# A change to a kernel

A Trainium2 kernel in Tile for eight cores. Each change is traced through the code before it is run; then its result is given, and at the end why.

## The reference

~~~python
import numpy as np
import jax
import jax.numpy as jnp
def _softmax(x, axis=-1):
    return jax.nn.softmax(x, axis=axis)
def _gelu(x):
    return jax.nn.gelu(x, approximate=True)
def _silu(x):
    return jax.nn.silu(x)
def _sigmoid(x):
    return jax.nn.sigmoid(x)
def _layernorm(x, axis=-1, eps=1e-5):
    m = jnp.mean(x, axis=axis, keepdims=True)
    v = jnp.var(x, axis=axis, keepdims=True)
    return (x - m) / jnp.sqrt(v + eps)
def _scatter_add(tgt, idx, src, axis=0):
    return tgt.at[idx].add(src)
def _segment_sum(src, seg, n):
    return jax.ops.segment_sum(src, seg, n)
kernel_name = 'mk_conv_preact_d2_conv_nhwc32_3b29c3'
def setup_float32(seed: int = 0):
    np.random.seed(seed)
    _w = jnp.asarray
    def _rec_inputs():
        import jax
        import jax.numpy as jnp
        _gk = jax.random.key(0)
        x = -7.109e-05 + 0.9999 * jax.random.normal(jax.random.fold_in(_gk, 1), (8, 512, 512, 32), jnp.float32)
        return x
    x = _rec_inputs()
    def _L0_conv_setup():
        import jax, jax.numpy as jnp
        import numpy as np
        B, H, Wd, C = (8, 512, 512, 32)
        MODES = 32
        key = jax.random.key(0)
        k1, k2 = jax.random.split(key)
        x = jax.random.normal(k1, (B, H, Wd, C), dtype=jnp.float32)
        scale = (2.0 / (C + C)) ** 0.5
        W = jax.random.normal(k2, (MODES, MODES, C, C), dtype=jnp.float32) * scale
        return {'x': x, 'W': W}
    _L0_conv_all = _L0_conv_setup()
    _L0_conv_in = {k: v for k, v in _L0_conv_all.items() if k in ('W', )}
    del _L0_conv_all
    def _L1_conv_setup():
        import jax, jax.numpy as jnp
        import numpy as np
        from jax import lax
        K = 5
        PAD = K - 1
        PAD_L = PAD // 2
        PAD_R = PAD - PAD_L
        def _mvcnn_down(inputs, w, b):
            kernel = jnp.transpose(w[:, :, 0, :], (1, 0, 2))
            def conv_row(x):
                return lax.conv_general_dilated(x, kernel, window_strides=(1,), padding=[(PAD_L, PAD_R)], dimension_numbers=('NWC', 'WIO', 'NWC'))
            rows = jnp.transpose(inputs, (1, 0, 2, 3))
            def step(carry, row):
                x = row + carry
                r = jax.nn.relu(conv_row(x) + b)
                return (r, r)
            init = jnp.zeros_like(rows[0])
            _, out_rows = lax.scan(step, init, rows)
            return jnp.transpose(out_rows, (1, 0, 2, 3))
        key = jax.random.key(0)
        k1, k2 = jax.random.split(key)
        B, H, W, C = (16, 256, 256, 32)
        inputs = jax.random.normal(k1, (B, H, W, C), dtype=jnp.float32)
        w = jax.random.normal(k2, (C, K, 1, C), dtype=jnp.float32) * 0.05
        b = jnp.zeros((C,), dtype=jnp.float32)
        return {'inputs': inputs, 'w': w, 'b': b}
    _L1_conv_all = _L1_conv_setup()
    _L1_conv_in = {k: v for k, v in _L1_conv_all.items() if k in ('w', 'b', )}
    del _L1_conv_all
    return {
        "x": x,
        "L0_conv_W": _L0_conv_in["W"],
        "L1_conv_w": _L1_conv_in["w"],
        "L1_conv_b": _L1_conv_in["b"],
    }
def reference_float32(x, L0_conv_W, L1_conv_w, L1_conv_b):
    import jax
    import jax.numpy as jnp
    def _L0_conv_ref(x, W):
        import jax, jax.numpy as jnp
        import numpy as np
        B, H, Wd, C = (8, 512, 512, 32)
        MODES = 32
        modes = W.shape[0]
        h, w = (x.shape[1], x.shape[2])
        xf = jnp.fft.rfft2(x, axes=(1, 2))
        low = xf[:, :modes, :modes, :]
        out_low = jnp.einsum('bxyc,xycd->bxyd', low, W.astype(xf.dtype))
        out_f = jnp.pad(out_low, ((0, 0), (0, xf.shape[1] - modes), (0, xf.shape[2] - modes), (0, 0)))
        return jnp.fft.irfft2(out_f, s=(h, w), axes=(1, 2))
    def _L1_conv_ref(inputs, w, b):
        import jax, jax.numpy as jnp
        import numpy as np
        from jax import lax
        K = 5
        PAD = K - 1
        PAD_L = PAD // 2
        PAD_R = PAD - PAD_L
        def _mvcnn_down(inputs, w, b):
            kernel = jnp.transpose(w[:, :, 0, :], (1, 0, 2))
            def conv_row(x):
                return lax.conv_general_dilated(x, kernel, window_strides=(1,), padding=[(PAD_L, PAD_R)], dimension_numbers=('NWC', 'WIO', 'NWC'))
            rows = jnp.transpose(inputs, (1, 0, 2, 3))
            def step(carry, row):
                x = row + carry
                r = jax.nn.relu(conv_row(x) + b)
                return (r, r)
            init = jnp.zeros_like(rows[0])
            _, out_rows = lax.scan(step, init, rows)
            return jnp.transpose(out_rows, (1, 0, 2, 3))
        return _mvcnn_down(inputs, w, b)
    def _gn(v, G=16, eps=1e-5):
        B_, H_, W_, C_ = v.shape
        g = v.reshape(B_, H_, W_, G, C_ // G)
        m = jnp.mean(g, axis=(1, 2, 4), keepdims=True)
        s = jnp.var(g, axis=(1, 2, 4), keepdims=True)
        return ((g - m) / jnp.sqrt(s + eps)).reshape(v.shape)
    def _ln_c(v, eps=1e-6):
        m = jnp.mean(v, axis=-1, keepdims=True)
        s = jnp.var(v, axis=-1, keepdims=True)
        return (v - m) / jnp.sqrt(s + eps)
    def _ln_t(v, eps=1e-5):
        m = jnp.mean(v, axis=-1, keepdims=True)
        s = jnp.var(v, axis=-1, keepdims=True)
        return (v - m) / jnp.sqrt(s + eps)
    def _to_tokens(v):
        B_, H_, W_, C_ = v.shape
        return v.reshape(B_, H_ * W_, C_)
    def _from_tokens(t, like):
        return t.reshape(like.shape)
    x = x + _L0_conv_ref(_gn(x), L0_conv_W)
    x = x + _L1_conv_ref(_gn(x), L1_conv_w, L1_conv_b)
    return x
_drawn_inputs = setup_float32
def setup_float32(seed=0):
    import zlib
    import numpy as np
    out = dict(_drawn_inputs(seed))
    spreads = {'L1_conv_b': (0.0, 0.1)}
    factors = {}
    for name, (base, spread) in spreads.items():
        noise = np.random.default_rng([zlib.crc32(name.encode()), seed]).standard_normal(out[name].shape)
        drawn = base * np.exp(spread * noise) if base else spread * noise
        out[name] = jnp.asarray(drawn.astype(out[name].dtype))
    for name, factor in factors.items():
        out[name] = (out[name] * factor).astype(out[name].dtype)
    return out
def setup_inputs():
    return {k: jnp.asarray(v).astype(jnp.bfloat16) for k, v in setup_float32(0).items()}
def reference(**inputs):
    out = reference_float32(**{k: v.astype(jnp.float32) for k, v in inputs.items()})
    return jax.tree.map(lambda v: v.astype(jnp.bfloat16), out)
~~~

## The kernel

This version passes the check below.

~~~python
import numpy as np
import ml_dtypes
from concourse import mybir
import concourse.bass as bass
from concourse.libnrt import logical_to_physical_core_id, get_dma_mask_from_physical
BF = mybir.dt.bfloat16
FP = mybir.dt.float32
ALU = mybir.AluOpType
ACTF = mybir.ActivationFunctionType
ET = mybir.EngineType
H = 512
N = 512 * 512
CR = 4
NCH = H // CR
RING = 4
SLOTS = 5
ND = 8
UR = 32
TB = 16
DEPTH = 2
EPS = 1e-5
def input_shard_spec():
    return {
        "x": (("core_a", "core_b", "hbm"), None, None, None),
        "L0_conv_W": (("core_a", "core_b", "hbm"), None, None, None),
    }
def _consts():
    b16 = ml_dtypes.bfloat16
    k = np.arange(32)
    t = np.arange(512)
    ang = 2 * np.pi * ((t[:, None] * k[None, :]) % 512) / 512.0
    cos, sin = np.cos(ang), np.sin(ang)
    F = np.stack([cos, -sin], -1).reshape(4, 128, 64).transpose(1, 0, 2)
    Gre = np.stack([cos, -sin], -1)
    Gim = np.stack([sin, cos], -1)
    G = np.stack([Gre, Gim], 1).reshape(4, 128, 2, 64).transpose(1, 0, 2, 3)
    a = np.where(k == 0, 1.0, 2.0) / N
    Rt = np.concatenate([(cos * a).T, (sin * a).T], 0)
    Rt = Rt.reshape(64, 64, 2, 4).transpose(2, 0, 1, 3).reshape(128, 256)
    E = np.stack([cos, -sin], -1).reshape(512, 64).T
    E2 = np.zeros((128, 2, 512))
    E2[:64, 0] = E
    E2[64:, 1] = E
    I = np.eye(128)
    c = np.arange(128) % 32
    D = (c[:, None] == c[None, :]).astype(float)
    A = (c[:, None] // 2 == c[None, :] // 2).astype(np.float32) / (2.0 * N)
    J = np.zeros((128, 64))
    J[2 * k + 1, 2 * k] = -1.0
    J[2 * k, 2 * k + 1] = 1.0
    cb = lambda v: np.ascontiguousarray(v.reshape(v.shape[0], -1)).astype(b16)
    return cb(I), cb(E2), np.concatenate([cb(F), cb(G), cb(D), cb(J)], 1), cb(Rt), A
def kernel(tc, ins, outs):
    nc = tc.nc
    x, W, cw, cbias = ins["x"], ins["L0_conv_W"], ins["L1_conv_w"], ins["L1_conv_b"]
    out = outs[0]
    PE, ACT, DVE, SP, g = nc.tensor, nc.scalar, nc.vector, nc.sync, nc.gpsimd
    ost = nc.alloc_sbuf_tensor("ost", [128, RING, 512], BF)
    rcv = [nc.alloc_sbuf_tensor(f"rcv{i}", [128, 7, 512], BF) for i in range(SLOTS)]
    ready = nc.alloc_semaphore("ready")
    sent = [nc.alloc_semaphore(f"sent{i}") for i in range(RING)]
    arrive = [nc.alloc_semaphore(f"arrive{i}") for i in range(SLOTS)]
    credit = [nc.alloc_semaphore(f"credit{i}") for i in range(SLOTS)]
    csent = nc.alloc_semaphore("csent")
    stored = nc.alloc_semaphore("stored")
    dsem = tc.alloc_semaphore("dsem", fresh=True)
    i_np, e2_np, big_np, rt_np, f32_np = _consts()
    i_d = nc.inline_tensor(i_np, "ci")
    e2_d = nc.inline_tensor(e2_np, "ce2")
    big_d = nc.inline_tensor(big_np, "cbig")
    rt_d = nc.inline_tensor(rt_np, "crt")
    f32_d = nc.inline_tensor(f32_np, "cf32")
    import contextlib
    with contextlib.ExitStack() as st:
        cpool = st.enter_context(tc.sbuf_pool(name="const", bufs=1))
        xpool = st.enter_context(tc.sbuf_pool(name="x", bufs=1))
        E2t = cpool.tile([128, 1024], BF, name="E2")
        E2 = E2t[:].rearrange("p (a b) -> p a b", a=2)
        I_t = cpool.tile([128, 128], BF, name="I")
        I = I_t[:]
        ones_t = cpool.tile([128, 128], BF, name="ones")
        ones = ones_t[:]
        W3 = cpool.tile([128, 3, 128], BF, name="W3")
        kapD = cpool.tile([128, 128], BF, name="kapD")
        bb = cpool.tile([128, 1], BF, name="bb")
        bf = cpool.tile([128, 1], FP, name="bf")
        sm = [cpool.tile([128, 8], FP, name=f"sm{i}") for i in range(4)]
        sct = cpool.tile([128, 24], FP, name="sct")
        sc = [sct[:, i:i + 1] for i in range(24)]
        S2 = cpool.tile([128, 128], BF, name="S2")
        hib = cpool.tile([128, 1], BF, name="hib")
        uL = [cpool.tile([128, 68 + TB], BF, name=f"uL{i}") for i in range(2)]
        uR = [cpool.tile([128, 68 + TB], BF, name=f"uR{i}") for i in range(2)]
        epool = st.enter_context(tc.sbuf_pool(name="early", bufs=1))
        xbt = [epool.tile([128, 4096], BF, name="xb0")]
        rrp = st.enter_context(tc.sbuf_pool(name="rr", bufs=2))
        ptmp = tc.sbuf_pool(name="tmpc", bufs=1)
        flat = lambda t: t.rearrange("p a b -> p (a b)")
        wmine = flat(rcv[4][:, 0:2])
        Wn = flat(rcv[4][:, 4:6])
        Ysb = flat(rcv[4][0:64, 2:4])
        XB = [flat(rcv[i][:, 2:4]).rearrange("p (a b c d) -> p a b c d", a=4, b=32, c=4) for i in (3, 1)]
        junk = rcv[3][:, 4]
        Yd = rcv[2][:, 4].rearrange("p (a b c) -> p a b c", a=8, b=32)
        Agg, diag, onesf = [rcv[2][:, i, 0:256].bitcast(FP) for i in range(3)]
        Z = flat(ost[:]).rearrange("p (r k c) -> p r k c", r=2, k=32)
        xt = {}
        xv = x[0].rearrange("(hc h) w c -> hc h (w c)", h=128)
        x0p = [xpool.tile([128, 8192], BF, name=f"x0p{i}") for i in range(2)]
        for wc in range(4):
            xt[0, wc] = x0p[wc // 2][:, (wc % 2) * 4096:(wc % 2) * 4096 + 4096]
            for hc in range(1, 4):
                xt[hc, wc] = xpool.tile([128, 4096], BF, name=f"x{hc}_{wc}")[:]
        def xblk(hc, q):
            return xt[hc, q // 32][:, (q % 32) * 128:(q % 32 + 1) * 128]
        tp_ = ptmp.__enter__()
        big = tp_.tile([128, 256], BF, name="big")[:]
        bg2 = flat(rcv[0][:, 0:2])[:, 0:big_np.shape[1] - 256]
        Rt = tp_.tile([128, 256], BF, name="Rt")
        F = big[:, 0:256].rearrange("p (a b) -> p a b", a=4)
        G = bg2[:, 0:512].rearrange("p (a r b) -> p a r b", a=4, r=2)
        DJ = rcv[0][:, 3, 0:192]
        D = DJ[:, 0:128]
        J = DJ[:, 128:192]
        wq = W3[:].rearrange("p a b -> p (a b)")[:, 0:160]
        M3 = rcv[0][:, 2, 0:384].rearrange("p (a b) -> p a b", a=3)
        short = [flat(rcv[3][:, 5:7]), flat(rcv[1][:, 0:2])]
        def load(wc, hc):
            SP.dma_start(out=xt[hc, wc], in_=xv[hc, :, wc * 4096:(wc + 1) * 4096])
        pW = tc.sbuf_pool(name="pW", bufs=1, side="right")
        pWp = pW.__enter__()
        Wsb = [pWp.tile([128, 8, 512], BF, name=f"Wsb{i}") for i in range(2)]
        pa = tc.sbuf_pool(name="pa", bufs=1)
        pap = pa.__enter__()
        SP.dma_start(out=big, in_=big_d[:, 0:256])
        def loads(wc):
            for hc in range(4):
                load(wc, hc)
            if wc == 0:
                SP.dma_start(out=bg2[:, 0:512], in_=big_d[:, 256:768])
                SP.dma_start(out=I, in_=i_d[:, :])
            if wc == 3:
                SP.dma_start(out=Agg, in_=f32_d[:, :])
                SP.dma_start(out=DJ, in_=big_d[:, 768:])
        loads(0)
        st.enter_context(tc.manual_schedule(engines={ET.Pool}))
        g.dma_start(out=Wn, in_=W[:, :, :, :].rearrange("k x c d -> (k x) (c d)"))
        for k in range(4):
            g.dma_start(out=wq[32 * k:32 * k + 32, :], in_=cw.rearrange("i k o c -> i (k o c)"))
            g.dma_start(out=bb[32 * k:32 * k + 32, :], in_=cbias.rearrange("(c o) -> c o", o=1))
        za = ACT.partition_id() >> 4
        zs = SP.partition_id() >> 4
        pid = SP.partition_id()
        st.enter_context(tc.manual_schedule(engines={ET.PE, ET.Activation, ET.DVE}))
        def grp(name, i):
            e = str(i.ins.engine)
            other = {"EngineType.Activation": "EngineType.DVE", "EngineType.DVE": "EngineType.Activation"}[e]
            tc.declare_no_dep(i.ins, group=name + other, reason="disjoint parts")
            tc.add_to_no_dep_group(name + e, i.ins)
        DVE.memset(ones, 1.0)
        for i in range(4):
            DVE.memset(sm[i][:], 0.0)
        for t in uL + uR:
            DVE.memset(t[:], 0.0)
        eps = sc[23]
        DVE.memset(eps, EPS)
        ACT.activation(sc[22], eps, ACTF.Sqrt)
        for i in (3, 1):
            DVE.memset(flat(rcv[i][:, 2:4]), 0.0)
        m3q = [lambda: DVE.memset(M3.rearrange("p a b -> p (a b)"), 0.0), lambda: DVE.tensor_copy(out=bf[:], in_=bb[:])]
        for sh in (-1, 0, 1):
            for ri in range(4):
                for ro in range(4):
                    k = 4 * sh + ri - ro + 2
                    if 0 <= k < 5:
                        m3q.append(lambda sh=sh, ri=ri, ro=ro, k=k: DVE.tensor_copy(out=M3[32 * ri:32 * ri + 32, sh + 1, 32 * ro:32 * ro + 32], in_=wq[32 * ri:32 * ri + 32, 32 * k:32 * k + 32]))
        psX = tc.psum_pool(name="psX", bufs=1)
        ppx = psX.__enter__()
        X = ppx.tile([128, 8, 64], FP, name="X")
        SS = ppx.tile([128, 2], FP, name="st")
        psA = tc.psum_pool(name="psA", bufs=1)
        pp = psA.__enter__()
        state = {"ss": True, "x": True}
        def ssmm(s):
            for j in range(8):
                PE.matmul(SS[:, 0:1], lhsT=s[:, j * 128:(j + 1) * 128], rhs=ones[:, 0:1], start=state["ss"], stop=True, skip_group_check=True)
                state["ss"] = False
        uw = pap.tile([128, 1024], BF, name="sq", bufs=4)[:, 0:512]
        DVE.memset(uw, 0.0)
        wt = pp.tile([128, 16, UR], FP, name="xtp")
        for i in range(10):
            PE.matmul(wt[:].rearrange("p a b -> p (a b)"), lhsT=ones, rhs=uw, start=True, stop=True, skip_group_check=True)
        def stage2(wc, Z, mid={}):
            PE.matmul(SS[0:32, 1:2], lhsT=Z[:, 0, 0, :], rhs=ones[:, 0:1], start=False, stop=True, skip_group_check=True)
            for gg in range(8):
                if gg in mid:
                    mid[gg]()
                for ri in range(2):
                    PE.matmul(X[:, gg, :], lhsT=Z[:, ri, 4 * gg:4 * gg + 4, :].rearrange("p a b -> p (a b)"), rhs=G[:, wc, ri, :],
                              start=state["x"], stop=True, skip_group_check=True)
                    state["x"] = False
        nvar1, s1, is1, Nm = sc[2:6]
        V1, m1 = sct[:, 0:2], sc[1]
        st1 = None
        def norm1_stats():
            nonlocal st1
            DVE.tensor_copy(out=sm[0][:, 0:1], in_=SS[:, 0:1])
            DVE.tensor_copy(out=sm[0][0:32, 1:2], in_=SS[0:32, 1:2])
            st1 = ppx.tile([128, 2], FP, name="st")
            PE.matmul(st1[:], lhsT=Agg[:], rhs=sm[0][:, 0:2], start=True, stop=True)
        xb0 = xbt[0][:].rearrange("p (r q) -> p r q", q=128)
        def xtr(bk):
            t = pp.tile([128, 16, UR], FP, name="xtp")
            for i in range(16):
                q = 16 * bk + i
                PE.matmul(t[:, i], lhsT=xblk(0, q), rhs=I[:, 0:UR], start=(i == 0), stop=True, skip_group_check=True)
            return t
        def xte(bk, t):
            ACT.copy(xb0[:, :, 16 * bk:16 * bk + 16].rearrange("p r q -> p q r"), t[:])
        xtsteps = {(1, 1): 0, (1, 2): 1, (1, 3): 2, (2, 1): 3, (2, 2): 4, (2, 3): 5, (3, 1): 6, (3, 2): 7}
        pendz, pends = None, None
        for wc in range(4):
            zt = [pp.tile([128, 8, 64], FP, name="z", bufs=5) for _ in range(4)]
            for hc in range(4):
                def zmm(c0):
                    for c in range(c0, c0 + 8):
                        PE.matmul(zt[c // 8][:, c % 8, :], lhsT=xt[hc, wc][:, c::32], rhs=F[:, hc, :], start=(hc == 0 and c % 8 == 0), stop=True, skip_group_check=True)
                last = wc == 3 and hc == 3
                def sq(qt):
                    s = pap.tile([128, 1024], BF, name="sq", bufs=4)[:] if qt < 2 else short[qt - 2]
                    src = xt[hc, wc][:, qt * 1024:(qt + 1) * 1024]
                    if qt == 1 or (qt == 3 and not last):
                        ACT.activation(s, src, ACTF.Square)
                    else:
                        DVE.tensor_tensor(out=s, in0=src, in1=src, op=ALU.mult)
                    return s
                def add(a, b):
                    DVE.tensor_tensor(out=a, in0=a, in1=b, op=ALU.add)
                if (wc, hc) in ((1, 3), (2, 1), (2, 2), (2, 3)):
                    for f in m3q[:6]:
                        f()
                    del m3q[:6]
                if wc == 0 and hc == 3:
                    DVE.transpose(out=wmine.rearrange("p (x d) -> p d x", d=32), in_=Wn.rearrange("p (c d) -> p d c", d=32))
                sqs = [sq(qt) for qt in range(4)]
                if not last:
                    add(sqs[0], sqs[2])
                    add(sqs[1], sqs[3])
                    if (wc, hc) != (3, 2):
                        g.tensor_tensor(out=sqs[0], in0=sqs[0], in1=sqs[1], op=ALU.add)
                    zmm(0)
                    zmm(8)
                    if hc == 0 and wc < 3:
                        loads(wc + 1)
                    zmm(16)
                    zmm(24)
                    if (wc, hc) in xtsteps:
                        bk = xtsteps[wc, hc]
                        xte(bk, xtr(bk))
                    if pends is not None:
                        ssmm(pends)
                    pends = sqs[0]
                    if (wc, hc) == (3, 2):
                        ssmm(sqs[0])
                        ssmm(sqs[1])
                else:
                    for c0 in range(0, 32, 8):
                        zmm(c0)
                if last:
                    def evac(b):
                        src = zt[b][:].rearrange("p c (k r) -> p r k c", r=2)
                        dst = Z[:, :, :, 8 * b:8 * b + 8]
                        if b != 2:
                            grp("Zw", ACT.copy(dst, src))
                        else:
                            grp("Zw", DVE.tensor_copy(out=dst, in_=src))
                    for b in range(4):
                        evac(b)
                    ACT.copy(Rt[0:1, 0:1], eps[0:1])
                    ACT.copy(E2t[0:1, 0:1], eps[0:1])
                    SP.dma_start(out=Rt[:], in_=rt_d[:, :])
                    SP.dma_start(out=E2t[:], in_=e2_d[:, :])
                    for s in sqs:
                        ssmm(s)
                    stage2(wc, Z, {4: norm1_stats})
                else:
                    if pendz is not None and hc == 0:
                        stage2(*pendz)
                        pendz = None
                    if hc == 3:
                        for b in range(4):
                            src = zt[b][:].rearrange("p c (k r) -> p r k c", r=2)
                            dst = Z[:, :, :, 8 * b:8 * b + 8]
                            if b % 2 == 0:
                                ACT.copy(dst, src)
                            else:
                                DVE.tensor_copy(out=dst, in_=src)
                        pendz = (wc, Z)
        with tc.collective(replica_groups=[list(range(8))], shared_outs=[t[:] for t in Wsb], sems=2) as cc:
            recv = cc.sems
            g.keepalive_nop([g.lower_ap(xt[3, 3])])
            for i in range(2):
                cc.remote_dma_broadcast_einops(Wsb[i][:], wmine[:, 512 * i:512 * i + 512], remote_sem=recv[i], repeat="R p f -> S p R f")
            for i in range(2):
                cc.wait_inc(recv[i], 16, acquire=[Wsb[i][:]])
        DVE.tensor_copy(out=V1, in_=st1[:])
        DVE.scalar_tensor_tensor(out=nvar1, in0=m1, scalar=m1, in1=V1[:, 0:1], op0=ALU.mult, op1=ALU.subtract)
        ACT.activation(is1, nvar1, ACTF.Sqrt, bias=eps, scale=-1.0)
        DVE.tensor_scalar(out=Nm, in0=m1, scalar1=float(N), scalar2=None, op0=ALU.mult)
        DVE.reciprocal(out=s1, in_=is1)
        psA.__exit__(None, None, None)
        psB = tc.psum_pool(name="psB", bufs=1)
        pp = psB.__enter__()
        def bank():
            return pp.tile([128, 512], FP, name="b", bufs=6)
        def warm(n):
            t = bank()
            for i in range(n):
                PE.matmul(t[:, 0:128], lhsT=ones, rhs=ones, start=True, stop=True, skip_group_check=True)
        warm(17)
        for hf in range(2):
            for j in range(4):
                q = slice(32 * j, 32 * j + 32)
                src = X[q, 4 * hf:4 * hf + 4].rearrange("p g (k r) -> p (g k) r", r=2)
                dst = XB[hf][q, :, :, j, :].rearrange("p g k r -> p (g k) r")
                if j % 2 == 0:
                    grp("XBw", DVE.tensor_scalar(out=dst, in0=src, scalar1=s1[q], scalar2=None, op0=ALU.mult))
                else:
                    grp("XBw", ACT.activation(dst, src, ACTF.Copy, scale=s1[q]))
            if hf == 0:
                i_ = DVE.tensor_scalar(out=XB[0][0:32, 0, 0, 0, 0:1], in0=X[0:32, 0, 0:1], scalar1=Nm[0:32], scalar2=s1[0:32], op0=ALU.subtract, op1=ALU.mult)
                tc.add_to_no_dep_group("XBwEngineType.DVE", i_.ins)
        pa.__exit__(None, None, None)
        pd = tc.sbuf_pool(name="pd", bufs=1)
        pdp = pd.__enter__()
        P = [pdp.tile([128, 8, 128], BF, name=f"P{i}") for i in range(4)]
        for t in P:
            g.memset(t[:].rearrange("p a b -> p (a b)"), 0.0)
        DVE.memset(onesf, 1.0)
        def extract(t, dst, b, eng, j, gn):
            q = slice(32 * j, 32 * j + 32)
            s = t[q].rearrange("p (g k f e) -> p g k f e", g=2, k=8, f=4)[:, :, :, j, :]
            d = dst[q, :, 16 * b:16 * b + 16].rearrange("p k (g e) -> p g k e", e=8)
            if eng == "A":
                grp(gn, ACT.copy(d, s))
            else:
                grp(gn, DVE.tensor_copy(out=d, in_=s))
        Ydf = Yd.rearrange("p k y r -> p k (y r)")
        Yx = [bank() for _ in range(4)]
        for hx in range(2):
            for hf in range(2):
                for b in range(2 * hx, 2 * hx + 2):
                    for i in range(2):
                        for kg in range(4 * hf, 4 * hf + 4):
                            gg = 2 * b + i
                            PE.matmul(Yx[b][:, i * 256 + kg * 32:i * 256 + kg * 32 + 32], lhsT=Wsb[hf][:, gg, (kg - 4 * hf) * 128:(kg - 4 * hf + 1) * 128],
                                      rhs=XB[hx][:, gg % 4, 4 * kg:4 * kg + 4].rearrange("p a b c -> p (a b c)"), start=True, stop=True, skip_group_check=True)
        for b in range(4):
            for j in range(4):
                extract(Yx[b], Ydf, b, "DADA"[j], j, "Ydw")
        pW.__exit__(None, None, None)
        pdT = tc.sbuf_pool(name="pT", bufs=1, side="right")
        pdTp = pdT.__enter__()
        T = pdTp.tile([128, 64, 128], BF, name="T")
        XDp = bank()
        for hf in range(2):
            xbv = XB[hf].rearrange("p g (k f) y r -> p k f g (y r)", f=4)
            for j in range(4):
                PE.matmul(XDp[32 * j:32 * j + 32, :].rearrange("p (k g e) -> p k g e", g=8, e=8)[:, :, 4 * hf:4 * hf + 4], lhsT=D[:, 32 * j:32 * j + 32],
                          rhs=xbv[:, :, j], start=True, stop=True, skip_group_check=True)
        Yp = [bank(), bank()]
        for kg in range(8):
            PE.matmul(Yp[kg // 4][0:64, 128 * (kg % 4):128 * (kg % 4) + 128], lhsT=Yd[:, kg].rearrange("p y r -> p (y r)"), rhs=I, start=True, stop=True, skip_group_check=True)
        Yf = Ysb
        grp("Yf", ACT.copy(Yf[:, 0:512], Yp[0][0:64]))
        y2 = Yd.rearrange("p k y r -> p (k y r)")
        xd2 = XDp[:]
        S = sm[1]
        DVE.scalar_tensor_tensor(out=S[0:32, 4:5], in0=y2[0:32, 0:1], scalar=0.5 / N, in1=y2[0:32, 0:1], op0=ALU.mult, op1=ALU.mult)
        DVE.scalar_tensor_tensor(out=S[0:32, 5:6], in0=y2[0:32, 1:2], scalar=-0.5 / N, in1=y2[0:32, 1:2], op0=ALU.mult, op1=ALU.mult)
        DVE.tensor_copy(out=S[0:32, 6:7], in_=y2[0:32, 0:1])
        grp("Yf", DVE.tensor_copy(out=Yf[:, 512:1024], in_=Yp[1][0:64]))
        DVE.scalar_tensor_tensor(out=junk, in0=y2, scalar=2.0 / N, in1=y2, op0=ALU.mult, op1=ALU.mult, accum_out=S[:, 2:3])
        DVE.scalar_tensor_tensor(out=junk[0:32, 0:64], in0=y2[0:32, 0:64], scalar=-1.5 / N, in1=y2[0:32, 0:64], op0=ALU.mult, op1=ALU.mult, accum_out=S[0:32, 3:4])
        DVE.scalar_tensor_tensor(out=junk, in0=xd2, scalar=4.0 / N, in1=y2, op0=ALU.mult, op1=ALU.mult, accum_out=S[:, 0:1])
        def hot(n):
            for i in range(n):
                PE.matmul(X[:].rearrange("p a b -> p (a b)"), lhsT=ones, rhs=E2t[:, 0:512], start=True, stop=True, skip_group_check=True)
        hot(2)
        def pstage(b):
            t = bank()
            for i in range(8):
                d = 8 * b + i
                for k in range(2):
                    PE.matmul(t[32 * k:32 * k + 32, 64 * i:64 * i + 64], lhsT=Yf[:, d::32], rhs=I[0:64, 0:64] if k % 2 == 0 else J[0:64, :],
                              start=True, stop=True, skip_group_check=True)
            ACT.copy(P[b][0:64, :, 0:64], t[0:64].rearrange("p (a b) -> p a b", b=64))
            (DVE if b < 2 else g).tensor_copy(out=P[b][64:128, :, 64:128], in_=P[b][0:64, :, 0:64])
        def tstage(b, eng):
            t = bank()
            for i in range(2):
                d = 2 * b + i
                PE.matmul(t[:, 256 * i:256 * i + 256], lhsT=P[d // 8][:, d % 8, :], rhs=Rt[:], start=True, stop=True, skip_group_check=True)
            dst = T[:].rearrange("p q (r d) -> p d (q r)", d=32)[:, 2 * b:2 * b + 2]
            src = t[:].rearrange("p (d e) -> p d e", d=2)
            if eng == "D":
                grp("Tw", DVE.tensor_copy(out=dst, in_=src))
            else:
                grp("Tw", ACT.copy(dst, src))
        def unit0(b, eng):
            t = bank()[:].rearrange("p (q r) -> p q r", r=UR)
            xs = xb0[:, :, 16 * b:16 * b + 16].rearrange("p r q -> p q r")
            if eng == "A":
                i_ = PE.matmul(t, lhsT=I, rhs=xs, start=True, stop=True, skip_group_check=True)
                for e in ("Activation", "DVE"):
                    tc.declare_no_dep(i_.ins, group="xbwEngineType." + e, reason="disjoint parts")
            for i in range(0, 16, 2):
                PE.matmul(t[:, i:i + 2], lhsT=T[:, 8 * b + i // 2, :], rhs=E2[:, :, 0:UR], start=(eng == "D" and i == 0), stop=True, skip_group_check=True)
            if eng == "A":
                grp("xbw", ACT.activation(xs, t, ACTF.Identity, bias=kap))
            else:
                grp("xbw", DVE.scalar_tensor_tensor(out=xs, in0=t, scalar=kap, in1=xs, op0=ALU.add, op1=ALU.add))
        V = sm[2]
        w1, w2, m2, var2, s2, is2, bs, nbs, kap = sc[6:15]
        X_ = mybir.AxisListType.X
        pstage(0)
        pstage(1)
        DVE.scalar_tensor_tensor(out=junk[0:32, 0:64], in0=xd2[0:32, 0:64], scalar=-2.0 / N, in1=y2[0:32, 0:64], op0=ALU.mult, op1=ALU.mult, accum_out=S[0:32, 1:2])
        hot(2)
        tstage(0, "A")
        tstage(1, "D")
        tstage(2, "A")
        tstage(3, "D")
        st2 = ppx.tile([128, 8], FP, name="st")
        PE.matmul(st2[:, 0:7], lhsT=Agg, rhs=S[:, 0:7], start=True, stop=True)
        pstage(2)
        tstage(4, "A")
        tstage(5, "D")
        DVE.tensor_reduce(out=V[:, 0:1], in_=st2[:, 0:2], axis=X_, op=ALU.add)
        DVE.tensor_reduce(out=V[:, 1:2], in_=st2[:, 2:6], axis=X_, op=ALU.add)
        DVE.tensor_copy(out=V[:, 2:3], in_=st2[:, 6:7])
        DVE.scalar_tensor_tensor(out=w1, in0=V[:, 0:1], scalar=is1, in1=nvar1, op0=ALU.mult, op1=ALU.subtract)
        DVE.scalar_tensor_tensor(out=w2, in0=V[:, 2:3], scalar=V[:, 2:3], in1=V[:, 1:2], op0=ALU.mult, op1=ALU.subtract)
        DVE.tensor_scalar(out=var2, in0=w1, scalar1=w2, scalar2=0.0, op0=ALU.subtract, op1=ALU.max)
        tstage(6, "A")
        pstage(3)
        tstage(7, "D")
        ACT.activation(is2, var2, ACTF.Sqrt, bias=eps)
        DVE.tensor_tensor(out=m2, in0=m1, in1=V[:, 2:3], op=ALU.add)
        tstage(8, "A")
        tstage(9, "D")
        g.tensor_scalar(out=diag, in0=I, scalar1=is2, scalar2=None, op0=ALU.mult)
        DVE.reciprocal(out=s2, in_=is2)
        g.tensor_tensor(out=bs, in0=bf[:], in1=is2, op=ALU.mult)
        g.tensor_tensor(out=kap, in0=bs, in1=m2, op=ALU.subtract)
        g.tensor_scalar(out=nbs, in0=bf[:], scalar1=is2, scalar2=-1.0, op0=ALU.mult, op1=ALU.mult)
        tstage(10, "A")
        tstage(11, "A")
        tstage(12, "D")
        tstage(13, "A")
        tstage(14, "D")
        tstage(15, "A")
        inv = ppx.tile([128, 128], FP, name="st")
        PE.matmul(inv[:], lhsT=onesf, rhs=diag, start=True, stop=True)
        vv = sm[3]
        DVE.tensor_scalar(out=hib[:], in0=kap, scalar1=-1.0, scalar2=None, op0=ALU.mult)
        DVE.tensor_copy(out=vv[0:32, 0:1], in_=hib[0:32])
        DVE.scalar_tensor_tensor(out=vv[32:64, 0:1], in0=kap[32:64], scalar=-1.0, in1=hib[32:64], op0=ALU.mult, op1=ALU.subtract)
        DVE.scalar_tensor_tensor(out=W3[:], in0=M3, scalar=s2, in1=inv[:].unsqueeze(1).to_broadcast([128, 3, 128]), op0=ALU.mult, op1=ALU.mult)
        g.tensor_scalar(out=kapD[:], in0=D, scalar1=vv[:, 0:1], scalar2=None, op0=ALU.mult)
        g.tensor_scalar(out=S2[:], in0=I, scalar1=s2, scalar2=None, op0=ALU.mult)
        for b in range(8):
            unit0(b, "DADDADAD"[b])
        xrow0 = xbt[0][:, 0:128]
        for t, q0, o in ((uL[0], 0, 1), (uR[0], 64 - TB, 2)):
            DVE.tensor_scalar(out=t[:, o:o + 64 + TB], in0=xrow0[:, q0:q0 + 64 + TB], scalar1=bs, scalar2=None, op0=ALU.subtract)
        def mask_for(s, d):
            m = get_dma_mask_from_physical(s, d)
            bits = [i for i in range(16) if m >> i & 1]
            k = (s * 4) % len(bits)
            return sum(1 << b for b in (bits + bits)[k:k + ND])
        with tc.tile_critical(name="comm", done={(dsem, 1): [ost[:]] + [t[:] for t in rcv]}) as section:
            g.sem_inc(dsem, 1)
            for arm in g.switch_core_id(n=128):
                rank = arm.logical % 8
                chip0 = arm.logical - rank
                def credit_out(slot):
                    for r in range(1, 8):
                        d = logical_to_physical_core_id(chip0 + r)
                        m = get_dma_mask_from_physical(arm.pa.phys, d)
                        g.remote_sem_update(remote_sem=credit[slot], local_sem=csent, pid=d % 8, routing_id=arm.pa.rid, dma_engine_mask=m & -m)
                if rank == 0:
                    for k in range(SLOTS):
                        credit_out(k)
                    for k in range(NCH - SLOTS):
                        g.wait_ge(stored, k + 1)
                        credit_out(k % SLOTS)
                    g.wait_ge(csent, NCH * 7)
                else:
                    d = logical_to_physical_core_id(chip0)
                    m = mask_for(arm.pa.phys, d)
                    for k in range(NCH):
                        g.wait_ge(ready, k + 1)
                        g.wait_ge(credit[k % SLOTS], k // SLOTS + 1)
                        g.remote_dma(rcv[k % SLOTS][:, rank - 1, :], ost[:, k % RING, :], remote_sem=arrive[k % SLOTS], local_sem=sent[k % RING],
                                     pid=d % 8, routing_id=arm.pa.rid, dma_engine_mask=m)
                    for i in range(RING):
                        g.wait_ge(sent[i], ((NCH - 1 - i) // RING + 1) * ND)
        rrs = {}
        prbank = None
        def xstore(row):
            if row < 128:
                return xbt[row // 32 % 2][:].rearrange("p (r q) -> p r q", q=128), row % 32
            return x0p[row // 64 % 2][:].rearrange("p (r q) -> p r q", q=128), row % 64
        def xchunk(k):
            t, r = xstore(4 * k)
            return t[:, r:r + 4].rearrange("p r q -> p (r q)")
        def xrow(h, q0, q1):
            t, r = xstore(h)
            return t[:, r, q0:q1]
        def produce(row0, nr):
            nw = 512 // nr
            hc, ho = row0 // 128, row0 % 128
            fs, evs = [], []
            for q0 in range(0, 128, nw):
                cell = {}
                def mm(kind, i, q0=q0, cell=cell):
                    def f():
                        if "t" not in cell:
                            cell["t"] = bank()[:].rearrange("p (w h) -> p w h", w=nw)
                        q = q0 + i
                        if kind == 0:
                            PE.matmul(cell["t"][:, i], lhsT=xblk(hc, q),
                                      rhs=I[:, ho:ho + nr], start=(i == 0), stop=True, skip_group_check=True)
                        else:
                            PE.matmul(cell["t"][:, i:i + 2], lhsT=T[:, q // 2, :], rhs=E2[:, :, row0:row0 + nr], start=False, stop=True, skip_group_check=True)
                    return f
                def ev(q0=q0, cell=cell):
                    t, r = xstore(row0)
                    ACT.activation(t[:, r:r + nr, q0:q0 + nw].rearrange("p r q -> p q r"), cell["t"], ACTF.Identity, bias=kap)
                fs += [mm(0, i) for i in range(nw)] + [mm(1, i) for i in range(0, nw, 2)]
                evs.append((min(len(fs) + 4, 128 // nw * (nw + nw // 2)), ev))
            for i, (pos, ev) in reversed(list(enumerate(evs))):
                fs.insert(pos, ev)
            return fs
        obs = {}
        def out_early(k):
            fs = []
            def kap_mm(a):
                if a == 0:
                    obs[k] = psC.tile([128, 4, 128], FP, name="ob", bufs=2)
                PE.matmul(obs[k][:, a], lhsT=ones, rhs=kapD[:], start=(a == 0), stop=True, skip_group_check=True)
            def x_mm(a):
                PE.matmul(obs[k][:, a], lhsT=xchunk(k)[:, a::4], rhs=I, start=False, stop=True, skip_group_check=True)
            for a in range(4):
                fs += [lambda a=a: kap_mm(a), lambda a=a: x_mm(a)]
            return fs
        def out_late(k):
            def r_mm(a):
                PE.matmul(obs[k][:, a], lhsT=rrs[k][:, a::4], rhs=S2[:], start=False, stop=True, skip_group_check=True)
            def ev():
                if k >= RING:
                    ACT.wait_ge(sent[k % RING], za + (k // RING) * ND)
                i_ = ACT.copy(ost[:, k % RING, :], obs[k][:].rearrange("p a b -> p (a b)"))
                tc.declare_no_dep(i_.ins, section, reason="slot semaphores order the ring")
                tc.add_to_no_dep_group("ostw", i_.ins)
                n_ = ACT.keepalive_nop([ACT.lower_ap(ost[:, k % RING, :])])
                tc.declare_no_dep(n_.ins, section, reason="slot semaphores order the ring")
                ACT.sem_inc(ready, 1)
            return [lambda a=a: r_mm(a) for a in range(4)] + [ev]
        units = [(r, 32) for r in range(32, 128, 32)] + [(r, 64) for r in range(128, 512, 64)]
        span = [(0, 28), (34, 60), (66, 88), (90, 125)] + [(r + (2 if r > 128 else 0), r + 60) for r in range(128, 448, 64)]
        psB.__exit__(None, None, None)
        psX.__exit__(None, None, None)
        psC = st.enter_context(tc.psum_pool(name="psC", bufs=1))
        bank = lambda: psC.tile([128, 512], FP, name="pr", bufs=2)
        pd.__exit__(None, None, None)
        ptmp.__exit__(None, None, None)
        xbt.append(st.enter_context(tc.sbuf_pool(name="xb", bufs=1)).tile([128, 4096], BF, name="xb1"))
        work, earlyq, lateq, ui = [], [], [], 0
        wend = 0
        def pace(q, slots):
            m = -(-len(q) // max(1, slots))
            for f in q[:m]:
                f()
            del q[:m]
        def fill(part, h):
            hh = h % CR
            if lateq and h <= 2 * CR + 1:
                if hh == 1:
                    pace(lateq, 1)
            elif lateq and h <= 10 * CR + 1:
                if 2 * hh + part >= 3:
                    pace(lateq, 1)
            elif lateq and 2 * hh + part >= 3:
                pace(lateq, 2 * (2 - hh) + 2 - part)
            if earlyq:
                pace(earlyq, 2 * (3 - hh) + 2 - part)
            if work:
                pace(work, 2 * (wend - h) + 2 - part)
        for h in range(H):
            j, k, hh = h % TB, h // CR, h % CR
            n = 2 * (-(-(63 + TB - j) // 2))
            cu, nx = h % 2, (h + 1) % 2
            e = 64 + TB
            if hh == 0:
                earlyq += out_early(k)
                psL = psC.tile([128, CR, 72 + TB], FP, name="psL", bufs=2)
                psR = psC.tile([128, CR, 72 + TB], FP, name="psR", bufs=2)
            if ui < len(units) and span[ui][0] == h:
                assert not work
                work, wend = produce(*units[ui]), span[ui][1]
                ui += 1
            def step(dst, src, w0, w1):
                DVE.scalar_tensor_tensor(out=dst, in0=src, scalar=nbs, in1=xrow(h + 1, w0, w1), op0=ALU.max, op1=ALU.add)
            for s in range(3):
                PE.matmul(psL[:, hh, 8:8 + n], lhsT=W3[:, s], rhs=uL[cu][:, s:s + n], start=(s == 0), stop=(s == 2), skip_group_check=True)
            if h + 1 < H:
                step(uL[nx][:, 1:1 + n], psL[:, hh, 8:8 + n], 0, n)
            def relu(half, src):
                c0 = TB if half else 8
                ACT.activation(rrs[k][:].rearrange("p (h q) -> p h q", h=4)[:, :, 64 * half:64 * half + 64], src[:, :, c0:c0 + 64], ACTF.Relu, bias=bs)
            if hh == CR - 1:
                rrs[k] = rrp.tile([128, 512], BF, name="rr")
                if k == 0:
                    relu(0, psL)
            fill(0, h)
            for s in range(3):
                PE.matmul(psR[:, hh, e - n:e], lhsT=W3[:, s], rhs=uR[cu][:, e + 1 - n + s:e + 1 + s], start=(s == 0), stop=(s == 2), skip_group_check=True)
            if h + 1 < H:
                if j == TB - 1:
                    step(uL[nx][:, 65:65 + TB], psR[:, hh, TB:2 * TB], 64, 64 + TB)
                    step(uR[nx][:, 2:2 + TB], psL[:, hh, 72 - TB:72], 64 - TB, 64)
                step(uR[nx][:, e + 2 - n:e + 2], psR[:, hh, e - n:e], 128 - n, 128)
            if hh == CR - 1:
                if k > 0:
                    relu(0, psL)
                relu(1, psR)
            fill(1, h)
            if hh == CR - 1:
                assert not lateq and not earlyq
                lateq += out_late(k)
        for f in lateq:
            f()
        for case in tc.Switch({ET.SP: pid != 0}, 2):
            if case == 0:
                with tc.manual_schedule(engines={ET.SP}):
                    dmas = {}
                    def fin(k):
                        n = SP.keepalive_nop([SP.lower_ap(rcv[k % SLOTS][:])])
                        for d in dmas[k]:
                            tc.add_manual_dep(n.ins, d.ins.name, mybir.DependencyInfo(mybir.DependencyClass.Sync, mybir.DependencyReason.DATA), reason="stored")
                        SP.sem_inc(stored, 1)
                        SP.sem_inc(sent[k % RING], ND)
                    def own(k):
                        SP.wait_ge(ready, zs + (k + 1))
                        d = SP.dma_start(out=out[0, k * CR:k * CR + CR].flatten().rearrange("(p f) -> p f", p=128), in_=ost[:, k % RING, :])
                        tc.declare_no_dep(d.ins, group="ostw", reason="slot semaphores order the ring")
                        dmas[k] = [d]
                    own(0)
                    for k in range(NCH):
                        if k + 1 < NCH:
                            own(k + 1)
                        SP.wait_ge(arrive[k % SLOTS], zs + (k // SLOTS + 1) * ND * 7)
                        dmas[k].append(SP.dma_start(out=out[1:8, k * CR:k * CR + CR].rearrange("b h w c -> b (h w c)").rearrange("b (p f) -> p b f", p=128), in_=rcv[k % SLOTS][:]))
                        if k >= DEPTH:
                            fin(k - DEPTH)
                    for k in range(NCH - DEPTH, NCH):
                        fin(k)
        pdT.__exit__(None, None, None)
~~~

## The check

Each version is built for the chip and then run in the instruction-level simulator with its race detector on. The run must end, and the outputs must be finite and agree with the reference within bounds. A version can fail by a data race, a semaphore race, a deadlock, NaN or inf, wrong values, a read of memory that it has not written, or a refusal by the build. The simulator fills memory that was never written with NaN and refuses most reads of bytes that still belong to an earlier tile. Tile gives a tile its slot at its first write; tiles of one tag take their slots in the order in which the code first writes them, while other ready work may be reordered; a deadlock over slots is found when the kernel is built.

## Change 1, to the kernel above

~~~diff
--- before.py
+++ after.py
@@ -509,7 +509,7 @@
         rrs = {}
         prbank = None
         def xstore(row):
-            if row < 128:
+            if row < 192:
                 return xbt[row // 32 % 2][:].rearrange("p (r q) -> p r q", q=128), row % 32
             return x0p[row // 64 % 2][:].rearrange("p (r q) -> p r q", q=128), row % 64
         def xchunk(k):
@@ -568,8 +568,8 @@
                 tc.declare_no_dep(n_.ins, section, reason="slot semaphores order the ring")
                 ACT.sem_inc(ready, 1)
             return [lambda a=a: r_mm(a) for a in range(4)] + [ev]
-        units = [(r, 32) for r in range(32, 128, 32)] + [(r, 64) for r in range(128, 512, 64)]
-        span = [(0, 28), (34, 60), (66, 88), (90, 125)] + [(r + (2 if r > 128 else 0), r + 60) for r in range(128, 448, 64)]
+        units = [(r, 32) for r in range(32, 192, 32)] + [(r, 64) for r in range(192, 512, 64)]
+        span = [(0, 28), (34, 60), (66, 92), (100, 124), (132, 150), (151, 189)] + [(r + 2, r + 60) for r in range(192, 448, 64)]
         psB.__exit__(None, None, None)
         psX.__exit__(None, None, None)
         psC = st.enter_context(tc.psum_pool(name="psC", bufs=1))
@@ -665,6 +665,4 @@
                         dmas[k].append(SP.dma_start(out=out[1:8, k * CR:k * CR + CR].rearrange("b h w c -> b (h w c)").rearrange("b (p f) -> p b f", p=128), in_=rcv[k % SLOTS][:]))
                         if k >= DEPTH:
                             fin(k - DEPTH)
-                    for k in range(NCH - DEPTH, NCH):
-                        fin(k)
         pdT.__exit__(None, None, None)
~~~

### Trace

1. The hunks in diff order.
 - `xstore`: threshold 128 → 192, so rows 128..191 move from `x0p[0]` to the two 32-row stores `xbt`.
 - `units` and `span`: rows 128 and 160 become two 32-row units, and the spans shift. Work uses tag `pr`, with `E2`, `T`, `I` and `xt` as operands.
 - The SP tail `for k in range(NCH - DEPTH, NCH): fin(k)` goes, with its keepalive waits and its increments of `stored` and `sent`.

2. List lengths. Units are 32, 64, 96, 128, 160, 192, 256, 320, 384, 448, which is ten. Spans are six literals plus `range(192, 448, 64)` = 192, 256, 320, 384, also ten. The pairing is 128↔(100,124), 160↔(132,150), 192↔(151,189), 256↔(194,252), ..., 448↔(386,444). `span[ui]` stays in range.

3. Does `assert not work` fire at h=151, one row after wend=150? `pace(work, 2 * (wend - h) + 2 - part)` gives 1 slot at h=150, part 1, so m = len(q) and the list empties. At h=151 the assert comes before any new work, and holds. The other gaps are wider: 92→100, 124→132, 189→194.

4. Store indices. Row 128: 128//32%2=0, offset 0 of `xbt[0]`. Row 160: `xbt[1]`, offset 0. Row 192: 192//64%2=1, `x0p[1]`, offset 0. Row 256: `x0p[0]`. A 32-row unit fits the 4096-column store and a 64-row unit fits 8192. Chunk 47 (rows 188..191) reads `xbt[1]` at offsets 28..31, inside the tile.

5. Are rows ready in time? `step` reads `xrow(h + 1)`. Row 96 is first read at h=95, written by 92. Row 128: h=127, by 124. Row 160: h=159, by 150. Row 192: h=191, by 189. Row 256: h=255, by 252. Row 448: h=447, by 444. Each producer is traced before its reader, so tracked dependencies put the write first.

6. Is a live row overwritten? The row-128 unit starts at h=100 on `xbt[0]`, holding 64..95. Their last step read is at h=94, and `out_early(23)` drains by h=95 (`assert not lateq and not earlyq`). The row-160 unit starts at h=132 on `xbt[1]`, holding 96..127: last step at h=126, chunk 31 drained at h=127. The row-320 unit starts at 258 on `x0p[1]`, after row 255's reads. No live row is lost.

7. Is `x0p` also a source? `xblk(0, q)` reads it for rows 32, 64 and 96, finished by h=92. The first write to it is now the row-192 unit at h=151, so the longer row-96 span is safe. Rows 128 and 160 use hc=1 with ho=0 and 32, from `xt[1, wc]`, which nothing overwrites.

8. Operands at row0=160: nw=16, `rhs=I[:, 32:64]`, `E2[:, :, 160:192]`. Output of the pair matmul is 2×32 columns and a tile is 16×32 = 512 fp32, one bank by the Trainium skill's PSUM page. Eight groups give 8×(16+8)+8 = 200 entries. `pr` has two buffers: group i is evacuated four entries into group i+1, before group i+2 first writes. The last evacuation is clamped to the end. PE and ACT follow program order here, so no cycle appears.

9. The removed tail: which waits need it? The loop calls `fin(k - DEPTH)` for 0..125, so `stored` reaches 126. Pool's largest wait is `stored` ≥ (127-5-0... corrected next).

10. Correction: `range(NCH - SLOTS)` ends at k=122, so the largest wait is 123 ≤ 126. ACT's waits: k=127 needs `sent[3]` ≥ 31·8=248; fins 3, 7, ..., 123 are 31 calls, 248. k=126 needs 248 on `sent[2]`; fins 2..122 give 248. k=124 and 125 likewise use fins up to 120 and 121. The missing fins 126 and 127 would only take the counts to 256, which nobody on rank 0 awaits. Other ranks' `sent` comes from their own remote DMAs.

11. Are the last stores then lost? The last four output DMAs lose their `keepalive_nop` waits. Nothing later rewrites `ost` or `rcv`: the last ring slots are written at k=127 and the last credits go to 127. The DMAs remain Tile-issued `dma_start` calls, and Tile emits a kernel-tail drain and barrier. How that drain covers DMAs inside the Switch lies in the builder, not in the printed lines; the tracked accesses point to coverage.

12. Forecast: no fault found. The riskiest new access is the row-160 unit overwriting `xbt[1]` from h=132, closed by `out_early(31)` having drained at h=127. The remaining doubt is completion of the final stores at the tail. A pass is expected.

Verdict before the run: it passes the check (chance of passing: 83 in 100).

### Result

The version passed the check.

## Why change 1 passed

A near version gave wrong values:

~~~text
AssertionError: relative error 3.110989e-02 > 2e-2
assert 0.031109894165196515 < 0.02
~~~

From that version to this one:

~~~diff
--- before.py
+++ after.py
@@ -570,5 +570,5 @@
             return [lambda a=a: r_mm(a) for a in range(4)] + [ev]
         units = [(r, 32) for r in range(32, 192, 32)] + [(r, 64) for r in range(192, 512, 64)]
-        span = [(0, 28), (34, 60), (66, 97), (100, 124), (132, 150), (151, 189)] + [(r + 2, r + 60) for r in range(192, 448, 64)]
+        span = [(0, 28), (34, 60), (66, 92), (100, 124), (132, 150), (151, 189)] + [(r + 2, r + 60) for r in range(192, 448, 64)]
         psB.__exit__(None, None, None)
         psX.__exit__(None, None, None)
~~~

The riskiest spot is the deadline of each unit. `xrow(h + 1)` in `step` first reads row r at h = r-1, before the fills of that iteration, so a unit must end by h = r-2. Nothing forces that except `span`: Tile orders accesses as traced, and a read traced before its write simply gets the older bytes where the same tile was written there before. This rule follows from the code.

Row 96 goes to `xbt[1]` at offset 0, over rows 32..63. It must end by 94, and `(66, 92)` does. With 97, `pace` has 18 of the 200 entries left at the left-hand read of h=95 and 15 at the right-hand read. The last evacuation is the final entry, columns 112..127, and it runs in `fill(1, 97)`. So the right-hand steps at h=95, 96 and 97 read rows 96, 97 and 98 there from rows 32, 33 and 34. `x_mm(0)` and `x_mm(1)` of chunk 24 also run before it. Old rows are finite, and the scan carries them on, which fits `relative error 3.110989e-02 > 2e-2` with no race or NaN reported. The message does not name the rows; they follow from the code, and the end of this span is all that differs between the two versions.

The other units have room: 124 against 126, 150 against 158, 189 against 190, 252 against 254.

On a chip. No chip run of this version is shown, and a pass in the simulator leaves that open.

The trace in hindsight. The forecast was right. Step 5 decided it: "Row 96 is first read at h=95, written by 92". Step 6 checked the other direction, and its numbers recount correctly.

Step 9 broke off at "(127-5-0..."; step 10 replaced it with the true figure, 123 against 126. The counts of 31 `fin` calls and 248 also hold.

Step 11 rested on a guess about the builder's tail drain covering the last four stores. The pass settles that for the simulator only. Step 12 named the overwrite of `xbt[1]` as the riskiest access; the near run shows the write deadline of a unit was the sharper edge.

To carry over. When the pacing of a hand-scheduled producer into a reused buffer is changed, compare the iteration of its last write with the first traced read of each row, here h = row - 1 before the fills. If the same tile still holds an older, finite row there, a late write makes the read return that row, unreported as a race.
